# Fp8 mixing, layer norm, grouped top-4 routing, shared and routed experts

A Trainium2 kernel in raw Bass, and a series of changes to it. Each change is traced through the code, then its result is given.

The kernel runs five engine streams that are ordered only by counted semaphores. After a first pass that finds the fp8 scales, sixteen groups of 256 tokens go through an fp8 cross product, a masked residual, a layer norm and a shared gated expert, while the vector engine routes each token and Pool scatters its slots to `slot_dram`. Then 32 experts each gather up to 160 rows of `xn_dram`, apply a gated network and scatter-add the result into `out`. The matmul operands of the expert networks are fp16 pairs: a high part from the scalar engine (`ew_hi`, `et_hi`) and a remainder from the vector engine (`ew_lo`, `et_lo`). Groups and experts alternate between two buffers, and same-engine chains on the vector engine and Pool are ordered by semaphores that the engine raises and awaits itself.

## The inputs

The reference program's inputs, by name, type and shape:

~~~text
x: float32 [4, 1024, 1024]
ctx_2048: float32 [4, 1024, 1024]
mask_Bx1xS2_ff0: float32 [4, 1, 1024]
L0_ffn_router_w: float32 [32, 1024]
L0_ffn_e_bias: float32 [32]
L0_ffn_W_gate: float32 [32, 1024, 512]
L0_ffn_W_up: float32 [32, 1024, 512]
L0_ffn_W_down: float32 [32, 512, 1024]
L0_ffn_shared_gate: float32 [1024, 1024]
L0_ffn_shared_up: float32 [1024, 1024]
L0_ffn_shared_down: float32 [1024, 1024]
~~~

## The kernel

This version passes the check below. Parts that the changes do not touch are left out, as marked.

~~~python
from contextlib import ExitStack
import numpy as np
import concourse.bass as bass
from concourse import mybir
ALU = mybir.AluOpType
ACT = mybir.ActivationFunctionType
AX = mybir.AxisListType
F32 = mybir.dt.float32
F16 = mybir.dt.float16
BF16 = mybir.dt.bfloat16
I32 = mybir.dt.int32
U32 = mybir.dt.uint32
P = 128
LN_EPS = 1e-5
FP8_MAX = 448.0
EXPONENT_BITS = 0x7F800000
FP8_MIN_NORMAL = 2.0 ** -6
ROUNDER = 1.5 * 2.0 ** 20
X_SCALE = 2.0 ** 10
W_SCALE = 2.0 ** 4
H_SCALE = 2.0 ** -2
UP_PROJ = 1.0 / (X_SCALE * W_SCALE)
DOWN_PROJ = 1.0 / (H_SCALE * W_SCALE)
NO_SLOT = 1.0e6
ROUTED_SCALE = 2.5
def moe_kernel(nc, x, ctx_in, mask, router_t, e_bias, w_gate, w_up, w_down, sh_gate, sh_up, sh_down, out,
               xn_dram, slot_dram):
    T, D = x.shape
    E = router_t.shape[1]
    I = w_gate.shape[1]
    SI = sh_gate.shape[1]
    TOPK, NGRP, TOPG = 4, 8, 3
    EPG = E // NGRP
    C = -(-(5 * T) // (4 * E))
    HC = C // 2
    G = 256
    NT = G // P
    GROUPS = T // G
    KD = D // P
    KS = SI // P
    KI = I // P
    BATCH_TILES = 8
    HALF = 512
    CH = 4
    XCHUNKS = T // (CH * P)
    CCHUNKS = XCHUNKS - 2
    COLS = 2 * E
    with ExitStack() as stack:
        def sb(name, shape, dt):
            return stack.enter_context(nc.sbuf_tensor(name, shape, dt))
        def sem(name):
            return stack.enter_context(nc.semaphore(name))
        W = sb("W", [P, 49152], F16)
        BIG = sb("BIG", [P, 24576], BF16)
        X = sb("X", [P, 2 * NT * D], F32)
        FR = sb("FR", [P, 4096], F32)
        XT = sb("XT", [P, 2 * KD * G], F16)
        HH = sb("HH", [P, 2 * KS * G], F16)
        SG = sb("SG", [P, 5 * G], F32)
# ... lines 60 to 113 left out
        PS = [stack.enter_context(nc.psum_tensor(f"ps{i}", [P, 512], F32)) for i in range(8)]
        def wview(at, k, n):
            return W[:, at:at + k * n].rearrange("p (k n) -> p k n", k=k)
        SW = [[wview((2 * m + v) * 8192, 8, 1024) for v in range(2)] for m in range(3)]
        EW = [[[wview(b * 24576 + (2 * m + v) * 4096, KI if m == 2 else KD, D if m == 2 else I) for v in range(2)]
# ... lines 119 to 177 left out
        def wait(eng, s, value):
            if isinstance(value, int) and value <= 0:
                return
            eng.wait_ge(s, value)
        def settle(eng):
            eng.wait_ge(consts_ready, 2)
        def carry(engine, col):
            return engine.tensor_tensor(expo[:, col:col + 1], expo[:, 0:1], expo[:, 0:1], ALU.add)
        class Chain:
            def __init__(self, eng, s):
                self.eng, self.s, self.before, self.n = eng, s, 0, 0
            def do(self, ins):
                ins.then_inc(self.s, 1)
                self.n += 1
            def sync(self):
                self.eng.wait_ge(self.s, self.before + self.n)
            def link(self, ins):
                self.do(ins)
                self.sync()
            def close(self):
                self.before, self.n = self.before + self.n, 0
        SW_PIECES = [(m, kh, ih) for ih in range(2) for m in range(2) for kh in range(2)]
# ... lines 200 to 205 left out
        def rows(dram, start, count):
            return dram[bass.ds(start, count), :]
        block = stack.enter_context(nc.Block())
        @block.sync
        def _(sp):
# ... lines 211 to 252 left out
            def xn_stores(f):
                for j in range(NT):
                    wait(sp, a_xn, 2 * f + j + 1)
                    sp.dma_start(rows(xn_dram, f * G + j * P, P), xn[j]).then_inc(st_xn[j], 16)
            def group(g, r, front=True, ctx_piece=True):
                if front:
                    wait(sp, st_out[1 - r], (g + r) * 16)
                    x_load(g + 1, 1 - r)
                    wait(sp, p_xm, 2 * g + 2)
                    mask_load(g + 1)
                if ctx_piece:
                    for j in range(2):
                        wait(sp, d_cq, 2 * g + 8 - 1 + j)
                        sp.dma_start(ctx_ring[j], rows(ctx_in, (2 * g + 8 + j) * P, P)).then_inc(ld_ctx[j], 16)
                if front:
                    xn_stores(g + 1)
                for j in range(NT):
                    wait(sp, d_out, 4 * g + 2 * j + 2)
                    sp.dma_start(rows(out, g * G + j * P, P), xbuf[r][:, j, :]).then_inc(st_out[r], 16)
            xn_stores(0)
            with sp.Fori(0, 6) as pair:
                group(pair * 2, 0)
                group(pair * 2 + 1, 1)
            for g in range(12, GROUPS - 1):
                group(g, g % 2, ctx_piece=False)
            def ew_load(e, m):
                if m < 4:
                    src = rows((w_gate, w_up)[m // 2], e * D + (m % 2) * 512, 512)
                    dst = ew_stage[m].rearrange("p (k i) -> p k i", k=4)
                else:
                    src = rows(w_down, e * I + (m % 2) * 256, 256)
                    dst = ew_stage[m].rearrange("p (k i) -> p k i", k=2)
                sp.dma_start(dst, src.rearrange("(k p) i -> p k i", p=P)).then_inc(ld_ew[m], 16)
            sp.wait_ge(pe_xa, 4 * GROUPS)
            sp.wait_ge(p_xm, 2 * GROUPS)
            for m in range(6):
# ... lines 289 to 300 left out
        def _(pool):
# ... lines 302 to 321 left out
            for half in range(2):
                ch.link(gp.affine_select(out=sel[:, :], in_=sel[:, :], compare_op=ALU.not_equal, fill=1.0,
                                         base=-E * half, pattern=[[-1, E]], channel_multiplier=1))
            gp.tensor_copy(identb[:, :], identf[:, :]).then_inc(consts_ready, 2)
            for c in range(XCHUNKS):
                pool.wait_ge(ve1_ready, c + 1)
                gp.tensor_tensor(a1[:, c * CH:(c + 1) * CH], ve1[:, :], expo[:, 0:CH], ALU.pow).then_inc(rs1_ready, 1)
            for n in range(2):
                pool.wait_ge(amax_ready, n + 1)
                gp.partition_all_reduce(sc1[:, 4 * n + 1:4 * n + 2], sc1[:, 4 * n:4 * n + 1], P,
                                        bass.bass_isa.ReduceOp.max).then_inc(amax_all, 1)
            def pool_carry(before):
                wait(pool, p_carry, before)
                carry(gp, 2).then_inc(p_carry, 1)
            def add_mask(f, b):
                pool.wait_ge(ld_mask, 16 * f + 16)
                for j in range(NT):
                    pool.wait_ge(a_v, 2 * f + j + 1)
                    gp.tensor_tensor(xbuf[b][:, j, :], xbuf[b][:, j, :], mask_sb, ALU.add).then_inc(p_xm, 1)
            def rstd2(f):
                wait(pool, a_xn, 2 * f)
                for j in range(NT):
                    pool.wait_ge(d_var, 2 * f + j + 1)
                    gp.tensor_tensor(rs2[:, j:j + 1], ve2[:, j:j + 1], expo[:, 0:1], ALU.pow).then_inc(p_rs, 1)
            def fill_slots(g):
                pool.wait_ge(d_route, g + 1)
                pool_carry(g)
                for m in range(NT * TOPK):
                    gp.indirect_dma_start(out=slot_dram[:, :],
                                          out_offset=bass.IndirectOffsetOnAxis(ap=dest[:, m:m + 1], axis=0),
                                          in_=payload[:, m, :], in_offset=None,
                                          bounds_check=E * C - 1, oob_is_err=False).then_inc(st_slot, 16)
            add_mask(0, 0)
            rstd2(0)
            pool.wait_ge(st_init, 32)
            def group(g, r, front=True):
                if front:
                    add_mask(g + 1, 1 - r)
                    rstd2(g + 1)
                fill_slots(g)
            with pool.Fori(0, 6) as pair:
                group(pair * 2, 0)
                group(pair * 2 + 1, 1)
            for g in range(12, GROUPS):
                group(g, g % 2, front=g < GROUPS - 1)
            pool.wait_ge(ld_tab, 16)
            ch.do(gp.tensor_scalar(gidx[:, :], tab[:, :, 0], float(T - 1), None, ALU.min))
            ch.do(gp.tensor_copy(sidx[:, :], tab[:, :, 0]))
            ch.do(gp.tensor_scalar(wts[:, :], tab[:, :, 1], DOWN_PROJ, None, ALU.mult))
            ch.sync()
            ch.close()
            SLOT_STEPS = ch.before
            def cols(e):
                return bass.ds(e * 2, 2)
            def gather(e, b, step, carries):
                gp.tensor_copy(gix[:, 2 * b:2 * b + 2], gidx[:, cols(e)]).then_inc(pool_step, 1)
                pool.wait_ge(pool_step, step)
                pool_carry(carries)
                for blk in range(2):
                    gp.indirect_dma_start(out=xg[b][:, blk, :], out_offset=None, in_=xn_dram[:, :],
                                          in_offset=bass.IndirectOffsetOnAxis(ap=gix[:, 2 * b + blk:2 * b + blk + 1],
                                                                              axis=0),
                                          bounds_check=T - 1, oob_is_err=False).then_inc(ld_xg[b], 16)
            def scatter(e, b, step, carries):
                gp.tensor_copy(six[:, 2 * b:2 * b + 2], sidx[:, cols(e)]).then_inc(pool_step, 1)
                pool.wait_ge(pool_step, step)
                pool.wait_ge(x_y, e * 4 + 4)
                pool_carry(carries)
                for blk in range(2):
                    gp.indirect_dma_start(out=out[:, :],
                                          out_offset=bass.IndirectOffsetOnAxis(ap=six[:, 2 * b + blk:2 * b + blk + 1],
                                                                               axis=0),
                                          in_=ybuf[b][:, blk, :], in_offset=None, bounds_check=T + C - 1,
                                          oob_is_err=True, compute_op=ALU.add).then_inc(st_y[b], 16)
            for j in range(NT):
                pool.wait_ge(st_xn[j], 16 * GROUPS)
            pool.wait_ge(pe_xt, 4 * GROUPS)
            gather(0, 0, SLOT_STEPS + 1, GROUPS)
            gather(1, 1, SLOT_STEPS + 2, GROUPS + 1)
            for b in range(2):
                pool.wait_ge(st_out[b], 16 * GROUPS)
            def expert(e, b, more=True):
                steps = e * 2 + (SLOT_STEPS + 3)
                if b == 1:
                    pool.wait_ge(st_y[0], e * 16 + 16)
                else:
                    wait(pool, st_y[1], e * 16)
                carries = e * 4 + (GROUPS + 2)
                if not more:
                    steps = SLOT_STEPS + 2 * E + (e - (E - 2)) - 1
                    carries = 4 * (E - 2) + GROUPS + 2 + 2 * (e - (E - 2))
                pool_carry(carries)
                scatter(e, b, steps, carries + 1)
                if more:
                    pool.wait_ge(x_xt, e * 3 + 3)
                    pool_carry(carries + 2)
                    gather(e + 2, b, steps + 1, carries + 3)
            with pool.Fori(0, E // 2 - 1) as pair:
                expert(pair * 2, 0)
                expert(pair * 2 + 1, 1)
            expert(E - 2, 0, more=False)
            expert(E - 1, 1, more=False)
            for b in range(2):
                pool.wait_ge(st_y[b], 16 * E)
        @block.scalar
        def _(act):
            ac = nc.scalar
# ... lines 429 to 459 left out
            def xq_evac(f):
                wait(act, pe_xa, 4 * f)
                for j in range(NT):
                    act.wait_ge(pe_xq, 2 * f + j + 1)
# ... lines 464 to 466 left out
            def ln2(f, b):
                for j in range(NT):
                    act.wait_ge(d_nb, 2 * f + j + 1)
                    ac.activation(xn[j], xbuf[b][:, j, :], ACT.Identity, bias=nb2[:, j:j + 1],
                                  scale=rs2[:, j:j + 1]).then_inc(a_xn, 1)
            def xt_hi(f):
                for j in range(NT):
                    for h in range(2):
                        act.wait_ge(pe_xt, 4 * f + 2 * j + h + 1)
                        ac.activation(xT[0][:, 4 * h:4 * h + 4, j * P:(j + 1) * P],
                                      PS[6 + h][:, :].rearrange("p (k t) -> p k t", k=4), ACT.Copy,
                                      scale=X_SCALE).then_inc(a_xh, 1)
# ... lines 479 to 492 left out
            for n in range(8, 12):
                split_hi(n)
            def group(g, r, front=True, ctx_piece=True, weights=None):
                for ic in range(KS):
                    act.wait_ge(pe_gu, 8 * g + ic + 1)
                    wait(act, d_t, 8 * g + (ic - 1 if ic > 1 else 0))
                    ac.activation(sig[ic % 2], PS[ic % 2][:, 0:G], ACT.Sigmoid, scale=UP_PROJ).then_inc(a_sig, 1)
                    act.wait_ge(d_h, 8 * g + ic + 1)
                    if ic == 0:
                        wait(act, pe_dn, 4 * g)
                    ac.activation(hT[0][:, ic, :], h32[ic % 2], ACT.Copy).then_inc(a_hh, 1)
                    if ic == 0:
                        act.wait_ge(pe_lg, g + 1)
                        ac.activation(lg[:, :], logit_ps, ACT.Copy, scale=UP_PROJ).then_inc(a_lg, 1)
                    if ic == 1:
                        act.wait_ge(pe_lt, g + 1)
                        wait(act, d_route, g)
                        ac.activation(s_sb[:, :, :], score_ps.rearrange("p (t e) -> p t e", t=NT),
                                      ACT.Sigmoid).then_inc(a_sc, 1)
                        if front:
                            x_scaled(g + 1, 1 - r)
                    if ctx_piece and ic in (3, 4):
                        j = ic - 3
                        act.wait_ge(ld_ctx[j], 16 * g + 16)
                        ctx_scaled(ctx_ring[j])
                    if front and ic == 6:
                        xq_evac(g + 1)
                if weights:
                    weights()
                if front:
                    ln2(g + 1, 1 - r)
                    xt_hi(g + 1)
            act.wait_ge(rw_lo, 1)
            with act.Fori(0, 6) as pair:
                group(pair * 2, 0)
                group(pair * 2 + 1, 1)
            for g in range(12, GROUPS - 1):
                group(g, g % 2, ctx_piece=False)
            def ew_hi(e, b, m, first=False):
                act.wait_ge(ld_ew[m], e * 16 + 16)
                if first and m == 0:
                    act.wait_ge(pe_gu, 8 * GROUPS)
                if not first:
                    wait(act, x_gu if m < 4 else x_dn, e * 4 - 4)
                stage = ew_stage[m]
                if m < 4:
                    dst = EW[b][m // 2][0][:, (m % 2) * 4:(m % 2) * 4 + 4, :]
                    stage = stage.rearrange("p (k i) -> p k i", k=4)
                else:
                    dst = EW[b][2][0][:, (m % 2) * 2:(m % 2) * 2 + 2, :]
                    stage = stage.rearrange("p (k i) -> p k i", k=2)
                ac.activation(dst, stage, ACT.Copy, scale=W_SCALE).then_inc(x_hi, 1)
            def et_hi(e):
                for s in range(3):
                    k = 3 if s < 2 else 2
                    act.wait_ge(x_xt, e * 3 + (s + 1))
                    ac.activation(eT[0][:, 3 * s:3 * s + k, :],
                                  PS[(2, 3, 6)[s]][:, 0:k * C].rearrange("p (k t) -> p k t", k=k), ACT.Copy,
                                  scale=X_SCALE).then_inc(x_xh, 1)
            group(GROUPS - 1, 1, front=False, ctx_piece=False,
                  weights=lambda: [ew_hi(0, 0, m, first=True) for m in range(6)])
            et_hi(0)
            act.wait_ge(pe_dn, 4 * GROUPS)
            for b in range(2):
                act.wait_ge(st_out[b], 16 * GROUPS)
            def expert(e, b, more=True):
                for ic in range(KI):
                    act.wait_ge(x_gu, e * 4 + (ic + 1))
                    wait(act, x_t, e * 4 + (ic - 1 if ic > 1 else 0))
                    ac.activation(sig[ic % 2][:, 0:C], PS[ic % 2][:, 0:C], ACT.Sigmoid, scale=UP_PROJ).then_inc(x_sig, 1)
                    act.wait_ge(x_h, e * 4 + (ic + 1))
                    if ic == 0:
                        wait(act, x_dn, e * 4)
                    ac.activation(ehT[0][:, ic, :], h32[ic % 2][:, 0:C], ACT.Copy).then_inc(x_hh, 1)
                    if more:
                        ew_hi(e + 1, 1 - b, ic)
                if more:
                    et_hi(e + 1)
                for u in range(4):
                    blk, hf = u // 2, u % 2
                    if more and u in (0, 2):
                        ew_hi(e + 1, 1 - b, 4 + u // 2)
                    settle(act)
                    if u == 0:
                        wait(act, st_y[b], (e - b) * 16)
                    act.wait_ge(x_dn, e * 4 + (u + 1))
                    ac.activation(ybuf[b][:, blk, hf * HALF:(hf + 1) * HALF], PS[4 + u % 2][0:HC, :], ACT.Copy,
                                  scale=wts[:, bass.ds(e * 2 + blk, 1)]).then_inc(x_y, 1)
            with act.Fori(0, E // 2 - 1) as pair:
                expert(pair * 2, 0)
                expert(pair * 2 + 1, 1)
            expert(E - 2, 0)
            expert(E - 1, 1, more=False)
        @block.vector
        def _(dve):
            ve = nc.vector
            ch = Chain(dve, d_chain)
            dve.wait_ge(consts_ready, 2)
# ... lines 591 to 593 left out
            def abs_max(view, col):
                ins = ve.tensor_reduce(amax[:, col:col + 1], view, AX.X, ALU.max, apply_absolute_value=True)
                return ins
            def x_abs_max(c):
                dve.wait_ge(ln1_done, c + 1)
                abs_max(p1_slot[c % 4], c).then_inc(p1_done, 1)
            for c in range(XCHUNKS):
# ... lines 601 to 607 left out
                ch.sync()
                ve.tensor_scalar(ve1[:, :], mv1[:, :, 1], LN_EPS, None, ALU.add).then_inc(ve1_ready, 1)
                if c:
                    x_abs_max(c - 1)
# ... lines 612 to 615 left out
            dve.wait_ge(p1_done, XCHUNKS)
            ve.tensor_reduce(sc1[:, 0:1], amax[:, 0:XCHUNKS], AX.X, ALU.max).then_inc(amax_ready, 1)
            def ctx_abs_max(c):
                dve.wait_ge(ld_p1[c % 4], 16 * (c // 4 + 1))
# ... lines 620 to 627 left out
            def fp8_round(v, scratch, dst):
                ch.link(ve.tensor_scalar(v, v, FP8_MAX, -FP8_MAX, ALU.min, ALU.max))
                ch.link(ve.tensor_scalar(scratch.bitcast(I32), v.bitcast(I32), EXPONENT_BITS, None, ALU.bitwise_and))
                ch.link(ve.tensor_scalar(scratch, scratch, FP8_MIN_NORMAL, ROUNDER, ALU.max, ALU.mult))
                ch.link(ve.tensor_tensor(v, v, scratch, ALU.add))
                return ve.tensor_tensor(dst, v, scratch, ALU.subtract)
# ... lines 634 to 652 left out
            dve.wait_ge(p1_done, XCHUNKS + CCHUNKS)
            ve.tensor_reduce(sc1[:, 4:5], amax[:, XCHUNKS:], AX.X, ALU.max).then_inc(amax_ready, 1)
            fp8_scale(1)
            ve.tensor_tensor(sc1[:, 9:10], sc1[:, 3:4], sc1[:, 7:8], ALU.mult).then_inc(scales_ready, 1)
# ... lines 657 to 670 left out
            def residual(f, b):
                for j in range(NT):
                    dve.wait_ge(p_xm, 2 * f + j + 1)
                    for h in range(2):
                        at = xbuf[b][:, j, h * HALF:(h + 1) * HALF]
                        dve.wait_ge(pe_xa, 4 * f + 2 * j + h + 1)
                        ve.scalar_tensor_tensor(out=at, in0=PS[2 + h][:, :], scalar=sc1[:, 9:10], in1=at,
                                                op0=ALU.mult, op1=ALU.add).then_inc(d_x2, 1)
                    dve.wait_ge(d_x2, 4 * f + 2 * j + 2)
                    for h in range(2):
# ... lines 681 to 683 left out
                    ch.link(ve.bn_aggr(mv2[:, j, :], st2[:, j, :, :]))
                    ve.tensor_scalar(ve2[:, j:j + 1], mv2[:, j, 1:2], LN_EPS, None, ALU.add).then_inc(d_var, 1)
            def shift(f):
                for j in range(NT):
# ... lines 688 to 709 left out
            def route_picks(g):
                dve.wait_ge(a_sc, g + 1)
                ch.link(ve.tensor_tensor(sc[:, :, :], s_sb[:, :, :], bias_sb[:, :].unsqueeze(1).to_broadcast([P, NT, E]),
                                         ALU.add))
                q = sc[:, :, :].rearrange("p t (g i) -> p (t g) i", i=EPG)
                ch.do(ve.tensor_tensor(g_a[:, :], q[:, :, 0], q[:, :, 1], ALU.max))
                ch.do(ve.tensor_tensor(g_b[:, :], q[:, :, 2], q[:, :, 3], ALU.max))
                ch.do(ve.tensor_tensor(g_c[:, :], q[:, :, 0], q[:, :, 1], ALU.add))
                ch.do(ve.tensor_tensor(g_d[:, :], q[:, :, 2], q[:, :, 3], ALU.add))
                ch.sync()
                ch.do(ve.tensor_tensor(g_a[:, :], g_a[:, :], g_b[:, :], ALU.add))
                ch.do(ve.tensor_tensor(g_c[:, :], g_c[:, :], g_d[:, :], ALU.max))
                ch.sync()
                ch.do(ve.tensor_tensor(g_a[:, :], g_a[:, :], g_c[:, :], ALU.max))
                ga = g_a[:, :].rearrange("p (t g) -> p t g", t=NT)
                ch.sync()
                carry(ve, 1)
                for j in range(NT):
                    ch.do(ve.max(g_top[:, j, :], ga[:, j, :]))
                ch.sync()
                carry(ve, 1)
                for j in range(NT):
                    ch.do(ve.max_index(g_idx[:, j, :], g_top[:, j, :], ga[:, j, :]))
                ch.sync()
                ch.link(ve.tensor_copy(g_idf[:, :, :], g_idx[:, :, :]))
                ch.link(ve.tensor_tensor(g_eq[:, :, :, :],
                                         iota_e[:, 0:NGRP].unsqueeze(1).unsqueeze(1).to_broadcast([P, NT, TOPG, NGRP]),
                                         g_idf[:, :, 0:TOPG].unsqueeze(3).to_broadcast([P, NT, TOPG, NGRP]),
                                         ALU.is_equal))
                ch.link(ve.tensor_reduce(g_b[:, :].rearrange("p (t g) -> p t g", t=NT),
                                         g_eq[:, :, :, :].rearrange("p t k g -> p t g k"), AX.X, ALU.add))
                ch.link(ve.tensor_tensor(masked[:, :, :].rearrange("p t (g i) -> p (t g) i", i=EPG), q,
                                         g_b[:, :].unsqueeze(2).to_broadcast([P, NT * NGRP, EPG]), ALU.mult))
                ch.do(ve.tensor_scalar(masked[:, :, :], masked[:, :, :], 0.0, None, ALU.add))
                ch.sync()
                carry(ve, 1)
                for j in range(NT):
                    ch.do(ve.max(e_top[:, j, :], masked[:, j, :]))
                ch.sync()
                carry(ve, 1)
                for j in range(NT):
                    ch.do(ve.max_index(e_idx[:, j, :], e_top[:, j, :], masked[:, j, :]))
                ch.sync()
                ch.link(ve.tensor_copy(e_idf[:, :, :], e_idx[:, :, 0:TOPK]))
                ch.link(ve.tensor_tensor(e_eq[:, :, :, :],
                                         iota_e[:, :].unsqueeze(1).unsqueeze(1).to_broadcast([P, NT, TOPK, E]),
                                         e_idf[:, :, :].unsqueeze(3).to_broadcast([P, NT, TOPK, E]), ALU.is_equal))
                with nc.allow_low_precision(reason="zeros and ones"):
                    ve.tensor_reduce(picks[:, :, :], e_eq[:, :, :, :].rearrange("p t k e -> p t e k"), AX.X,
                                     ALU.add).then_inc(d_picks, 1)
                ch.link(ve.tensor_tensor(e_pr[:, :, :, :], e_eq[:, :, :, :],
                                         s_sb[:, :, :].unsqueeze(2).to_broadcast([P, NT, TOPK, E]), ALU.mult))
                ch.link(ve.tensor_reduce(r_w[:, :, :], e_pr[:, :, :, :], AX.X, ALU.add))
                ch.link(ve.tensor_reduce(r_den[:, :], r_w[:, :, :], AX.X, ALU.add))
                ch.link(ve.tensor_scalar(r_den[:, :], r_den[:, :], 1e-20, None, ALU.add))
                ch.link(ve.reciprocal(r_den[:, :], r_den[:, :]))
                ch.link(ve.tensor_tensor(r_w[:, :, :], r_w[:, :, :], r_den[:, :].unsqueeze(2).to_broadcast([P, NT, TOPK]),
                                         ALU.mult))
            def route_slots(g):
                dve.wait_ge(pe_pos, g + 1)
                ch.link(ve.tensor_tensor(e_pr[:, :, :, :], e_eq[:, :, :, :],
                                         pos_ps.unsqueeze(2).to_broadcast([P, NT, TOPK, E]), ALU.mult))
                ch.link(ve.tensor_reduce(r_pos[:, :, :], e_pr[:, :, :, :], AX.X, ALU.add))
                ch.do(ve.tensor_scalar(r_ge[:, :, :], r_pos[:, :, :], float(C), NO_SLOT, ALU.is_ge, ALU.mult))
                ch.do(ve.scalar_tensor_tensor(out=r_pos[:, :, :], in0=e_idf[:, :, :], scalar=float(C),
                                              in1=r_pos[:, :, :], op0=ALU.mult, op1=ALU.add))
                ch.do(ve.tensor_tensor(cum[:, :], cum[:, :], picks[:, 0, :], ALU.add))
                ch.sync()
                wait(dve, st_slot, g * (16 * NT * TOPK))
                ch.do(ve.tensor_tensor(dest[:, :].rearrange("p (t k) -> p t k", t=NT), r_pos[:, :, :], r_ge[:, :, :],
                                       ALU.add))
                ch.do(ve.tensor_scalar(payload[:, :, 1].rearrange("p (t k) -> p t k", t=NT), r_w[:, :, :],
                                       ROUTED_SCALE, None, ALU.mult))
                ch.do(ve.tensor_copy(payload[:, :, 0].rearrange("p (t k) -> p t k", t=NT),
                                     tokid[:, :].unsqueeze(2).to_broadcast([P, NT, TOPK])))
                ch.link(ve.tensor_tensor(cum[:, :], cum[:, :], picks[:, 1, :], ALU.add))
                ch.do(ve.tensor_scalar(tokid[:, :], tokid[:, :], float(G), None, ALU.add))
                ch.do(ve.tensor_copy(cumb[:, :], cum[:, :]))
                ch.sync()
                ve.tensor_copy(sc1[:, 10:11], sc1[:, 9:10]).then_inc(d_route, 1)
            def add_shared(g, r, u):
# ... lines 791 to 793 left out
                ve.scalar_tensor_tensor(out=at, in0=PS[4 + u % 2][:, :], scalar=DOWN_PROJ, in1=at, op0=ALU.mult,
                                        op1=ALU.add).then_inc(d_out, 1)
            def group(g, r, front=True, ctx_piece=True, weights=None):
                for ic in range(KS):
                    n = 8 * g + ic
                    bank = PS[ic % 2]
                    dve.wait_ge(a_sig, n + 1)
                    ve.scalar_tensor_tensor(out=gup, in0=bank[:, G:2 * G], scalar=H_SCALE * UP_PROJ * UP_PROJ,
                                            in1=sig[ic % 2], op0=ALU.mult, op1=ALU.mult).then_inc(d_t, 1)
                    dve.wait_ge(d_t, n + 1)
                    wait(dve, a_hh, 8 * g + (ic - 1 if ic > 1 else 0))
                    ve.tensor_tensor(h32[ic % 2], gup, bank[:, 0:G], ALU.mult).then_inc(d_h, 1)
                    if ic == 1:
                        route_picks(g)
                    if front and ic in (2, 3):
                        x_round(g + 1, ic - 2, M_main)
                    if ctx_piece and ic in (4, 5):
                        j = ic - 4
                        dve.wait_ge(a_cv, 2 * g + 8 + j + 1)
                        tile = (2 * g + 8 + j) & 15
                        wait(dve, pe_xa, (g >> 2) * 16)
                        fp8_round(ctx_ring[j], M_main, BIG[:, bass.ds(tile * D, D)]).then_inc(d_cq, 1)
                    if ic == 6:
                        route_slots(g)
                    dve.wait_ge(a_hh, n + 1)
                    ve.tensor_tensor(hT[1][:, ic, :], h32[ic % 2], hT[0][:, ic, :], ALU.subtract).then_inc(d_hl, 1)
                if front:
                    residual(g + 1, 1 - r)
                    shift(g + 1)
                if weights:
                    weights(0)
                add_shared(g, r, 0)
                if weights:
                    weights(1)
                add_shared(g, r, 1)
                if front:
                    xt_lo(g + 1, 0)
                if weights:
                    weights(2)
                add_shared(g, r, 2)
                if front:
                    xt_lo(g + 1, 1)
                if weights:
                    weights(3)
                add_shared(g, r, 3)
            ch.close()
            STEPS = GROUP_STEPS
            base = ch.before
            with dve.Fori(0, 6) as pair:
                for r in range(2):
                    ch.before, ch.n = pair * (2 * STEPS) + (base + r * STEPS), 0
                    group(pair * 2 + r, r)
                    assert ch.n == STEPS, ch.n
            ch.before, ch.n = base + 12 * STEPS, 0
            def ew_lo(e, b, m):
                dve.wait_ge(x_hi, e * 6 + (m + 1))
                stage = ew_stage[m]
                k = 4 if m < 4 else 2
                src = stage.rearrange("p (k i) -> p k i", k=k)
                cut = (slice(None), slice((m % 2) * k, (m % 2) * k + k), slice(None))
                hi, lo = EW[b][m // 2]
                ve.scalar_tensor_tensor(out=lo[cut], in0=src, scalar=W_SCALE, in1=hi[cut], op0=ALU.mult,
                                        op1=ALU.subtract).then_inc(x_lo, 1)
            def et_lo(e):
                for s in range(3):
                    k = 3 if s < 2 else 2
                    dve.wait_ge(x_xh, e * 3 + (s + 1))
                    ve.scalar_tensor_tensor(out=eT[1][:, 3 * s:3 * s + k, :],
                                            in0=PS[(2, 3, 6)[s]][:, 0:k * C].rearrange("p (k t) -> p k t", k=k),
                                            scalar=X_SCALE, in1=eT[0][:, 3 * s:3 * s + k, :], op0=ALU.mult,
                                            op1=ALU.subtract).then_inc(x_xl, 1)
            for g in range(12, GROUPS):
                last = g == GROUPS - 1
                group(g, g % 2, front=not last, ctx_piece=False,
                      weights=(lambda n: ew_lo(0, 0, n)) if last else None)
            ew_lo(0, 0, 4)
            ew_lo(0, 0, 5)
            et_lo(0)
            def expert(e, b, more=True):
                for ic in range(KI):
                    bank = PS[ic % 2]
                    dve.wait_ge(x_sig, e * 4 + (ic + 1))
                    ve.scalar_tensor_tensor(out=gup[:, 0:C], in0=bank[:, G:G + C], scalar=H_SCALE * UP_PROJ * UP_PROJ,
                                            in1=sig[ic % 2][:, 0:C], op0=ALU.mult, op1=ALU.mult).then_inc(x_t, 1)
                    dve.wait_ge(x_t, e * 4 + (ic + 1))
                    wait(dve, x_hh, e * 4 + (ic - 1 if ic > 1 else 0))
                    ve.tensor_tensor(h32[ic % 2][:, 0:C], gup[:, 0:C], bank[:, 0:C], ALU.mult).then_inc(x_h, 1)
                    dve.wait_ge(x_hh, e * 4 + (ic + 1))
                    ve.tensor_tensor(ehT[1][:, ic, :], h32[ic % 2][:, 0:C], ehT[0][:, ic, :],
                                     ALU.subtract).then_inc(x_hl, 1)
                    if more:
                        ew_lo(e + 1, 1 - b, ic)
                if more:
                    et_lo(e + 1)
                    ew_lo(e + 1, 1 - b, 4)
                    ew_lo(e + 1, 1 - b, 5)
            with dve.Fori(0, E // 2 - 1) as pair:
                expert(pair * 2, 0)
                expert(pair * 2 + 1, 1)
            expert(E - 2, 0)
            expert(E - 1, 1, more=False)
        @block.tensor
        def _(pe):
            te = nc.tensor
            def product(out_ps, weights, data, chunks, cols):
                (whi, wlo), (xhi, xlo) = weights, data
# ... lines 900 to 903 left out
            def down(out_ps, acts, weights, chunks, toks, cols):
                (hhi, hlo), (whi, wlo) = acts, weights
                steps = [(a, b, k) for k in range(chunks) for a, b in ((hhi, whi), (hhi, wlo), (hlo, whi))]
                for n, (a, b, k) in enumerate(steps):
                    ins = te.matmul(out_ps, a[:, k, toks], b[:, k, cols], start=n == 0, stop=n == len(steps) - 1)
                return ins
# ... lines 910 to 917 left out
            def cross(f):
# ... lines 919 to 922 left out
                for j in range(NT):
                    pe.wait_ge(a_xq, 2 * f + j + 1)
                    for h in range(2):
                        if j:
                            pe.wait_ge(d_x2, 4 * f + h + 1)
                        for k in range(KD):
                            ctx_at = (batch & 1) * (8 * D) + (k * D + h * HALF)
                            ins = te.matmul(PS[2 + h][:, :], xqT[:, k, j * P:(j + 1) * P], BIG[:, bass.ds(ctx_at, HALF)],
                                            start=k == 0, stop=k == KD - 1)
                        ins.then_inc(pe_xa, 1)
            def xt_transpose(f, j):
                pe.wait_ge(a_xn, 2 * f + j + 1)
                for h in range(2):
                    if j == 0:
                        pe.wait_ge(a_xq, 2 * f + h + 1)
                    else:
                        pe.wait_ge(d_xl, 4 * f + h + 1)
                    for k in range(4):
                        ins = te.transpose(PS[6 + h][:, k * P:(k + 1) * P], xn[j][:, (4 * h + k) * P:(4 * h + k + 1) * P],
                                           identf[:, :])
                    ins.then_inc(pe_xt, 1)
            def group(g, r, front=True):
                pe.wait_ge(d_xl, 4 * g + 4)
                for ic in range(KS):
                    wait(pe, d_h, 8 * g + (ic - 1 if ic > 1 else 0))
                    cols = slice(ic * P, (ic + 1) * P)
                    product(PS[ic % 2][:, 0:G], SW[0], xT, KD, cols)
                    product(PS[ic % 2][:, G:2 * G], SW[1], xT, KD, cols).then_inc(pe_gu, 1)
                    if ic == 0:
                        pe.wait_ge(d_x2, 4 * g + 4)
                        for k in range(KD):
                            for v in range(2):
                                ins = te.matmul(logit_ps, rw[:, k, :], xT[v][:, k, :], start=k + v == 0,
                                                stop=k == KD - 1 and v == 1)
                        ins.then_inc(pe_lg, 1)
                    if ic == 1:
                        pe.wait_ge(a_lg, g + 1)
                        for j in range(NT):
                            ins = te.matmul(score_ps[:, j * E:(j + 1) * E], lg[:, j * P:(j + 1) * P], sel[:, :],
                                            start=True, stop=True)
                        ins.then_inc(pe_lt, 1)
                    if ic == 5:
                        pe.wait_ge(d_picks, g + 1)
                        pe.wait_ge(a_sc, g + 1)
                        wait(pe, d_route, g)
                        te.matmul(pos_ps[:, 0, :], tri[:, :], picks[:, 0, :], start=True, stop=False)
                        te.matmul(pos_ps[:, 0, :], ones[:, :], cumb[:, :], start=False, stop=True)
                        te.matmul(pos_ps[:, 1, :], tri[:, :], picks[:, 1, :], start=True, stop=False)
                        te.matmul(pos_ps[:, 1, :], ones[:, :], picks[:, 0, :], start=False, stop=False)
                        te.matmul(pos_ps[:, 1, :], ones[:, :], cumb[:, :], start=False, stop=True).then_inc(pe_pos, 1)
                    if front and ic == 6:
                        xq_transpose(g + 1)
                if front:
                    cross(g + 1)
                pe.wait_ge(d_hl, 8 * g + 8)
                for u in range(4):
                    j, h = u // 2, u % 2
                    wait(pe, d_out, 4 * g + (u - 1 if u > 1 else 0))
                    if front and u in (2, 3):
                        xt_transpose(g + 1, u - 2)
                    down(PS[4 + u % 2][:, :], hT, SW[2], KS, slice(j * P, (j + 1) * P),
                         slice(h * HALF, (h + 1) * HALF)).then_inc(pe_dn, 1)
            pe.wait_ge(consts_ready, 2)
            xq_transpose(0)
            cross(0)
            xt_transpose(0, 0)
            xt_transpose(0, 1)
            pe.wait_ge(rw_lo, 1)
            pe.wait_ge(sw_lo, 12)
            with pe.Fori(0, 6) as pair:
                group(pair * 2, 0)
                group(pair * 2 + 1, 1)
            for g in range(12, GROUPS):
                group(g, g % 2, front=g < GROUPS - 1)
            def et_transpose(e, b):
                pe.wait_ge(ld_xg[b], (e - b) * 16 + 32)
                for s in range(3):
                    for k in range(3 if s < 2 else 2):
                        for blk in range(2):
# ... lines 1002 to 1009 left out
            pe.wait_ge(d_out, 4 * GROUPS)
            def expert(e, b, more=True):
                pe.wait_ge(x_lo, e * 6 + 4)
                pe.wait_ge(x_xl, e * 3 + 3)
                for ic in range(KI):
                    wait(pe, x_h, e * 4 + (ic - 1 if ic > 1 else 0))
                    cols = slice(ic * P, (ic + 1) * P)
                    product(PS[ic % 2][:, 0:C], EW[b][0], eT, KD, cols)
                    product(PS[ic % 2][:, G:G + C], EW[b][1], eT, KD, cols).then_inc(x_gu, 1)
                if more:
                    et_transpose(e + 1, 1 - b)
                pe.wait_ge(x_lo, e * 6 + 6)
                pe.wait_ge(x_hl, e * 4 + 4)
                for u in range(4):
                    blk, h = u // 2, u % 2
                    wait(pe, x_y, e * 4 + (u - 1 if u > 1 else 0))
                    down(PS[4 + u % 2][0:HC, :], ehT, EW[b][2], KI, slice(blk * HC, (blk + 1) * HC),
                         slice(h * HALF, (h + 1) * HALF)).then_inc(x_dn, 1)
            with pe.Fori(0, E // 2 - 1) as pair:
                expert(pair * 2, 0)
                expert(pair * 2 + 1, 1)
            expert(E - 2, 0)
            expert(E - 1, 1, more=False)
GROUP_STEPS = 62
def kernel(**inputs):
    import concourse.bacc as bacc
    from concourse.bass_utils import run_bass_kernel_spmd
    a = {k: np.asarray(v) for k, v in inputs.items()}
    T, D = 4096, 1024
# ... lines 1039 to 1053 left out
    for name, v in data.items():
        v = np.ascontiguousarray(v)
        arrays[f"in_{name}"] = v
        args.append(nc.dram_tensor(f"in_{name}", v.shape, mybir.dt.from_np(v.dtype), kind="ExternalInput").ap())
    args.append(nc.dram_tensor("out_rows", (T + 160, D), F32, kind="ExternalOutput").ap())
    args.append(nc.dram_tensor("xn_rows", (T, D), F32).ap())
    args.append(nc.dram_tensor("slots", (32 * 160, 2), F32).ap())
# ... lines 1061 to 1064 left out
~~~

## The check

Each version is built for the chip and then run in the instruction-level simulator with its race detector on. The run must end, and the outputs must be finite and agree with the reference within bounds. A version can fail by a data race (a PSUM bank conflict among them), a semaphore race, a deadlock, NaN or inf, wrong values, a read of memory that it has not written, or a refusal by the build. The simulator fills memory that was never written with NaN and refuses most reads of bytes that still belong to an earlier tile.

## Change 1, to the kernel above

~~~diff
--- before.py
+++ after.py
@@ -345,7 +345,7 @@
                     gp.tensor_tensor(rs2[:, j:j + 1], ve2[:, j:j + 1], expo[:, 0:1], ALU.pow).then_inc(p_rs, 1)
             def fill_slots(g):
                 pool.wait_ge(d_route, g + 1)
-                pool_carry(g)
+                carry(gp, 2)
                 for m in range(NT * TOPK):
                     gp.indirect_dma_start(out=slot_dram[:, :],
                                           out_offset=bass.IndirectOffsetOnAxis(ap=dest[:, m:m + 1], axis=0),
~~~

In `fill_slots`, the call `pool_carry(g)`, which waits on `p_carry` and increments it, becomes a bare `carry(gp, 2)` that does neither. Two things are to be checked: whether successive Pool writes of `expo[:, 2:3]` are ordered as the race detector requires, and whether `p_carry` reaches every value that the remaining `pool_carry` calls, starting with `gather(0, 0, SLOT_STEPS + 1, GROUPS)`, wait for.

`fill_slots(g)` writes `expo[:, 2:3]` once for each g from 0 to 15. Where `front` holds, `add_mask(g + 1, 1 - r)` is issued between two such writes and raises `p_xm`; `residual` awaits that before raising the `d_var` that `rstd2(g + 1)` awaits. Each Q7 core works in queue order, so the earlier write is finished by then.

Group 15 has `front` false. Between its write and that of `fill_slots(14)` stand only eight indirect DMAs and the wait for `d_route` 16. `route_slots(15)` awaits `st_slot`, but those increments come from the DMAs, not from the earlier write or from a later compute instruction on Pool. The two writes are unordered, a data race. On a chip this race alone would be harmless, since both store the same sum.

`p_carry` also stays at 0, while `gather(0, 0, SLOT_STEPS + 1, GROUPS)` waits for 16, which only `pool_carry` could supply. That deadlock stands later in Pool's stream, so the race is met first.

Verdict: it fails with a data race.

Result: the version failed with a data race.

~~~text
RaceCondition: Single-core race (core 0)
WRITE(expo) without proper synchronization with prior op WRITE(expo) which is Pool instruction #225, but this WRITE is only synchronized with Pool instructions through #224.
Prior Instruction I-626 :  PL TensorTensor wait:S[d_route]>=15 out=[dt.float32@expo_set+2:[[4, 128], [1, 1]]] in=[dt.float32@expo_set:[[4, 128], [1, 1]], dt.float32@expo_set:[[4, 128], [1, 1]]] op=AluOpType.add 
Current Instruction I-652 :  PL TensorTensor wait:S[d_route]>=16 out=[dt.float32@expo_set+2:[[4, 128], [1, 1]]] in=[dt.float32@expo_set:[[4, 128], [1, 1]], dt.float32@expo_set:[[4, 128], [1, 1]]] op=AluOpType.add 
~~~

## Change 2, to the kernel above

~~~diff
--- before.py
+++ after.py
@@ -386,7 +386,7 @@
                 gp.tensor_copy(six[:, 2 * b:2 * b + 2], sidx[:, cols(e)]).then_inc(pool_step, 1)
                 pool.wait_ge(pool_step, step)
                 pool.wait_ge(x_y, e * 4 + 4)
-                pool_carry(carries)
+                carry(gp, 2)
                 for blk in range(2):
                     gp.indirect_dma_start(out=out[:, :],
                                           out_offset=bass.IndirectOffsetOnAxis(ap=six[:, 2 * b + blk:2 * b + blk + 1],
~~~

In `scatter`, the call `pool_carry(carries)`, which waits on `p_carry` and increments it, becomes a bare `carry(gp, 2)`, and the `carries` argument goes unused. Two things are to be checked: whether `p_carry` reaches the values that the other `pool_carry` calls in `expert` and `gather` wait for, and whether each write of `expo[:, 2:3]` is ordered against the Pool writes of that column around it.

Sixteen `fill_slots` calls and two `gather` calls leave `p_carry` at 18. In `expert(0, 0)`, `carries` is 18, so `pool_carry(carries)` passes and makes it 19. `scatter` then issues its bare write and leaves `p_carry` as it is. `pool_carry(carries + 2)` waits for 20. Only `pool_carry` raises `p_carry`, always from Pool, and every further call stands behind this wait, so 19 is final.

`gather(2, 0, ...)` stands behind it as well. `ld_xg[0]` keeps the 32 of expert 0, while PE in `expert(1, 1)` calls `et_transpose(2, 0)` and waits for 64. The scalar engine then stops in `et_hi(2)` and the vector engine in `et_lo(2)`.

As for `expo[:, 2:3]`, the `six` copy follows the write of `pool_carry(18)` in the queue and raises `pool_step`, which Pool awaits before the bare write. Each core works in order, so those two writes are ordered. The next write is the one that is never issued. No race comes first, and the streams deadlock.

Verdict: it deadlocks.

Result: the version deadlocked.

~~~text
DeadlockException: Deadlock detected!
simulate(): machine quiescent with 40 timeline(s) still parked — deadlock:
  core 0 I-1705: parked on SemWait { wait: SyncWait { sync_type: semaphore, id: 185, ant_name: Some("x_xt"), wait_mode: sem_ge_reg, wait_value: None, wait_reg: Some("Activation_tmp_1702") }, receive_overhead_ns: 8 }
  core 0 I-1707: parked on DeviceAcquire { device: Engine { engine: Activation, component: WAIT_STAGE }, role: OTHER, parts: DeviceParts { mask: 65535, mode: 0 } }
  core 0 I-3896: parked on SemWait { wait: SyncWait { sync_type: semaphore, id: 191, ant_name: Some("x_xh"), wait_mode: sem_ge_reg, wait_value: None, wait_reg: Some("DVE_tmp_3893") }, receive_overhead_ns: 7 }
[cut]
~~~

## Change 3, to the kernel above

~~~diff
--- before.py
+++ after.py
@@ -720,14 +720,13 @@
                 ch.do(ve.tensor_tensor(g_a[:, :], g_a[:, :], g_b[:, :], ALU.add))
                 ch.do(ve.tensor_tensor(g_c[:, :], g_c[:, :], g_d[:, :], ALU.max))
                 ch.sync()
-                ch.do(ve.tensor_tensor(g_a[:, :], g_a[:, :], g_c[:, :], ALU.max))
+                ch.link(ve.tensor_tensor(g_a[:, :], g_a[:, :], g_c[:, :], ALU.max))
                 ga = g_a[:, :].rearrange("p (t g) -> p t g", t=NT)
-                ch.sync()
-                carry(ve, 1)
+                settle(dve)
                 for j in range(NT):
                     ch.do(ve.max(g_top[:, j, :], ga[:, j, :]))
                 ch.sync()
-                carry(ve, 1)
+                settle(dve)
                 for j in range(NT):
                     ch.do(ve.max_index(g_idx[:, j, :], g_top[:, j, :], ga[:, j, :]))
                 ch.sync()
@@ -740,13 +739,12 @@
                                          g_eq[:, :, :, :].rearrange("p t k g -> p t g k"), AX.X, ALU.add))
                 ch.link(ve.tensor_tensor(masked[:, :, :].rearrange("p t (g i) -> p (t g) i", i=EPG), q,
                                          g_b[:, :].unsqueeze(2).to_broadcast([P, NT * NGRP, EPG]), ALU.mult))
-                ch.do(ve.tensor_scalar(masked[:, :, :], masked[:, :, :], 0.0, None, ALU.add))
-                ch.sync()
-                carry(ve, 1)
+                ch.link(ve.tensor_scalar(masked[:, :, :], masked[:, :, :], 0.0, None, ALU.add))
+                settle(dve)
                 for j in range(NT):
                     ch.do(ve.max(e_top[:, j, :], masked[:, j, :]))
                 ch.sync()
-                carry(ve, 1)
+                settle(dve)
                 for j in range(NT):
                     ch.do(ve.max_index(e_idx[:, j, :], e_top[:, j, :], masked[:, j, :]))
                 ch.sync()
~~~

In `route_picks`, the four `carry(ve, 1)` instructions become `settle(dve)` waits on `consts_ready`, and two `ch.do` and `ch.sync` pairs become `ch.link`. Two things are to be checked: whether each `ve.max` and `ve.max_index` starts only after its inputs in `g_a`, `g_top`, `masked` and `e_top` have landed, and whether `ch.n` still equals `GROUP_STEPS` for every group.

`ch.do` attaches one increment to an instruction, `ch.sync` waits for `before + n`, and `ch.link` is the two together. The last maximum into `g_a` is now a link, so DVE has awaited it before the first `ve.max`. The two `ve.max` that fill `g_top` are `ch.do` calls, and the `ch.sync` after their loop awaits both before `ve.max_index`. `masked` is finished by its link, and `e_top` by the sync after its two `ve.max`.

The Trainium skill (VectorE: DVE Perf Modes) lists the semaphore alone as enough against a stale same-engine read, so the dropped instruction between wait and read supplied no order that is needed. `settle(dve)` waits for `consts_ready` 2, which DVE already awaited at its start, so it cannot block.

`carry(ve, 1)` was never handed to `ch`, so its removal takes nothing from `n`. Each rewritten pair counted one, and each link counts one. `route_picks` adds 29 either way, the group total stays at 62, and each `ch.before` still matches `d_chain`.

Verdict: it passes the check.

Result: the version passed the check.

## Change 4, to the kernel above

~~~diff
--- before.py
+++ after.py
@@ -270,7 +270,9 @@
                     wait(sp, d_out, 4 * g + 2 * j + 2)
                     sp.dma_start(rows(out, g * G + j * P, P), xbuf[r][:, j, :]).then_inc(st_out[r], 16)
             xn_stores(0)
-            with sp.Fori(0, 6) as pair:
+            group(0, 0)
+            group(1, 1)
+            with sp.Fori(1, 6) as pair:
                 group(pair * 2, 0)
                 group(pair * 2 + 1, 1)
             for g in range(12, GROUPS - 1):
@@ -359,7 +361,9 @@
                     add_mask(g + 1, 1 - r)
                     rstd2(g + 1)
                 fill_slots(g)
-            with pool.Fori(0, 6) as pair:
+            group(0, 0)
+            group(1, 1)
+            with pool.Fori(1, 6) as pair:
                 group(pair * 2, 0)
                 group(pair * 2 + 1, 1)
             for g in range(12, GROUPS):
@@ -416,7 +420,9 @@
                     pool.wait_ge(x_xt, e * 3 + 3)
                     pool_carry(carries + 2)
                     gather(e + 2, b, steps + 1, carries + 3)
-            with pool.Fori(0, E // 2 - 1) as pair:
+            expert(0, 0)
+            expert(1, 1)
+            with pool.Fori(1, E // 2 - 1) as pair:
                 expert(pair * 2, 0)
                 expert(pair * 2 + 1, 1)
             expert(E - 2, 0, more=False)
@@ -523,7 +529,9 @@
                     ln2(g + 1, 1 - r)
                     xt_hi(g + 1)
             act.wait_ge(rw_lo, 1)
-            with act.Fori(0, 6) as pair:
+            group(0, 0)
+            group(1, 1)
+            with act.Fori(1, 6) as pair:
                 group(pair * 2, 0)
                 group(pair * 2 + 1, 1)
             for g in range(12, GROUPS - 1):
@@ -564,21 +572,23 @@
                     if ic == 0:
                         wait(act, x_dn, e * 4)
                     ac.activation(ehT[0][:, ic, :], h32[ic % 2][:, 0:C], ACT.Copy).then_inc(x_hh, 1)
-                    if more:
+                    if more and ic < 3:
                         ew_hi(e + 1, 1 - b, ic)
                 if more:
                     et_hi(e + 1)
                 for u in range(4):
                     blk, hf = u // 2, u % 2
-                    if more and u in (0, 2):
-                        ew_hi(e + 1, 1 - b, 4 + u // 2)
+                    if more and u != 2:
+                        ew_hi(e + 1, 1 - b, (3, 4, None, 5)[u])
                     settle(act)
                     if u == 0:
                         wait(act, st_y[b], (e - b) * 16)
                     act.wait_ge(x_dn, e * 4 + (u + 1))
                     ac.activation(ybuf[b][:, blk, hf * HALF:(hf + 1) * HALF], PS[4 + u % 2][0:HC, :], ACT.Copy,
                                   scale=wts[:, bass.ds(e * 2 + blk, 1)]).then_inc(x_y, 1)
-            with act.Fori(0, E // 2 - 1) as pair:
+            expert(0, 0)
+            expert(1, 1)
+            with act.Fori(1, E // 2 - 1) as pair:
                 expert(pair * 2, 0)
                 expert(pair * 2 + 1, 1)
             expert(E - 2, 0)
@@ -811,7 +821,7 @@
                         j = ic - 4
                         dve.wait_ge(a_cv, 2 * g + 8 + j + 1)
                         tile = (2 * g + 8 + j) & 15
-                        wait(dve, pe_xa, (g >> 2) * 16)
+                        wait(dve, pe_xa, 4 * g + 4)
                         fp8_round(ctx_ring[j], M_main, BIG[:, bass.ds(tile * D, D)]).then_inc(d_cq, 1)
                     if ic == 6:
                         route_slots(g)
@@ -839,7 +849,9 @@
             ch.close()
             STEPS = GROUP_STEPS
             base = ch.before
-            with dve.Fori(0, 6) as pair:
+            group(0, 0)
+            group(1, 1)
+            with dve.Fori(1, 6) as pair:
                 for r in range(2):
                     ch.before, ch.n = pair * (2 * STEPS) + (base + r * STEPS), 0
                     group(pair * 2 + r, r)
@@ -867,7 +879,6 @@
                 group(g, g % 2, front=not last, ctx_piece=False,
                       weights=(lambda n: ew_lo(0, 0, n)) if last else None)
             ew_lo(0, 0, 4)
-            ew_lo(0, 0, 5)
             et_lo(0)
             def expert(e, b, more=True):
                 for ic in range(KI):
@@ -881,13 +892,17 @@
                     dve.wait_ge(x_hh, e * 4 + (ic + 1))
                     ve.tensor_tensor(ehT[1][:, ic, :], h32[ic % 2][:, 0:C], ehT[0][:, ic, :],
                                      ALU.subtract).then_inc(x_hl, 1)
-                    if more:
-                        ew_lo(e + 1, 1 - b, ic)
+                    if ic == 0:
+                        ew_lo(e, b, 5)
+                    elif more and ic < 3:
+                        ew_lo(e + 1, 1 - b, ic - 1)
                 if more:
                     et_lo(e + 1)
-                    ew_lo(e + 1, 1 - b, 4)
-                    ew_lo(e + 1, 1 - b, 5)
-            with dve.Fori(0, E // 2 - 1) as pair:
+                    for m in range(2, 5):
+                        ew_lo(e + 1, 1 - b, m)
+            expert(0, 0)
+            expert(1, 1)
+            with dve.Fori(1, E // 2 - 1) as pair:
                 expert(pair * 2, 0)
                 expert(pair * 2 + 1, 1)
             expert(E - 2, 0)
@@ -989,7 +1004,9 @@
             xt_transpose(0, 1)
             pe.wait_ge(rw_lo, 1)
             pe.wait_ge(sw_lo, 12)
-            with pe.Fori(0, 6) as pair:
+            group(0, 0)
+            group(1, 1)
+            with pe.Fori(1, 6) as pair:
                 group(pair * 2, 0)
                 group(pair * 2 + 1, 1)
             for g in range(12, GROUPS):
@@ -1025,7 +1042,9 @@
                     wait(pe, x_y, e * 4 + (u - 1 if u > 1 else 0))
                     down(PS[4 + u % 2][0:HC, :], ehT, EW[b][2], KI, slice(blk * HC, (blk + 1) * HC),
                          slice(h * HALF, (h + 1) * HALF)).then_inc(x_dn, 1)
-            with pe.Fori(0, E // 2 - 1) as pair:
+            expert(0, 0)
+            expert(1, 1)
+            with pe.Fori(1, E // 2 - 1) as pair:
                 expert(pair * 2, 0)
                 expert(pair * 2 + 1, 1)
             expert(E - 2, 0)
~~~

The first two groups and experts are peeled out of the loops, some `ew_hi` and `ew_lo` calls move later, and one `pe_xa` wait becomes `4 * g + 4`. Two things are to be checked: whether `x_hi` and `x_lo` still count the pieces in the order their waiters assume, and whether PE reaches `4 * g + 4` on `pe_xa` without needing DVE to pass that wait.

ACT issues `ew_hi` for expert e + 1 with pieces 0, 1, 2 at `ic` 0 to 2 and 3, 4, 5 at `u` 0, 1, 3: six increments in piece order, as `e * 6 + (m + 1)` assumes. DVE takes pieces 0 to 4 of expert 0 before `et_lo(0)` and piece 5 at `ic == 0` of `expert(0, 0)`. Each expert then takes the next one's 0 and 1 at `ic` 1 and 2 and 2 to 4 after `et_lo`; its own piece 5 does not depend on `more`. So `e * 6 + 4` and `e * 6 + 6` on PE mean what they did. Piece 5 follows `ic` 0, whose product PE issues before its `e * 6 + 6` wait, so the later call closes no cycle.

At `ic` 4 DVE has already awaited `a_sig` 8g + 5. That sigmoid awaited `pe_gu` 8g + 5, a product issued after `cross(g)`. The Trainium skill (TensorE: Matmul & The Clock Gate) says matmuls complete in program order, and each `cross` raises `pe_xa` four times, so 4g + 4, which is at least the old `(g >> 2) * 16`, is already reached.

Peeling keeps every index. DVE's two peeled groups count 124, and the loop starts at `pair` 1 with `base` + 124.

Verdict: it passes the check.

Result: the version passed the check.

## Change 5, on top of change 4

~~~diff
--- before.py
+++ after.py
@@ -572,7 +572,7 @@
                     if ic == 0:
                         wait(act, x_dn, e * 4)
                     ac.activation(ehT[0][:, ic, :], h32[ic % 2][:, 0:C], ACT.Copy).then_inc(x_hh, 1)
-                    if more and ic < 3:
+                    if more:
                         ew_hi(e + 1, 1 - b, ic)
                 if more:
                     et_hi(e + 1)
~~~

In the scalar engine's `expert`, `ew_hi(e + 1, 1 - b, ic)` now runs for every `ic` instead of the first three, while the calls in the `u` loop stay. Two things are to be checked: whether each `x_hi` value that `ew_lo` waits for means its own piece `m` is written, and whether every `ew_hi` read of `ew_stage[3]` precedes the reload of that stage.

In ACT's `expert(0, 0)` the `ic` loop now issues pieces 0 to 3 of expert 1, and `(3, 4, None, 5)[u]` adds 3, 4 and 5. `x_hi` rises seven times. Values 7 to 10 still stand for pieces 0 to 3, but 11, awaited by `ew_lo(1, 1, 4)`, is raised by the second copy of piece 3.

That copy reads `ew_stage[3]` when value 10 may already have released `ew_lo(1, 1, 3)`. Its own wait, `ld_ew[3]` at 32, stays true across a reload, so it does not hold the read ahead of one.

The destination decides first. Both calls write `EW[1][1][0][:, 4:8, :]`, a view of `W`. Before the first copy ACT awaited `x_h` 4, which covers its work through the `ic` 3 sigmoid. Afterwards it awaits only `x_xt`, for transposes that PE issues ahead of its `x_lo` 6 wait, and a load count already at 32. Neither reports the first copy, so the second write races with it. Equal copies alone would not harm a chip; the miscount, which takes effect once the second copy completes, would.

Verdict: it fails with a data race.

Result: the version failed with a data race.

~~~text
RaceCondition: Single-core race (core 0)
WRITE(W) without proper synchronization with prior op WRITE(W) which is Activation instruction #546, but this WRITE is only synchronized with Activation instructions through #544.
Prior Instruction I-1882 : ACT Activation wait:S[ld_ew3]>=32 out=[dt.float16@W_set+34816:[[49152, 128], [1, 2048]]] in=[dt.float32@BIG_set+6144:[[12288, 128], [1, 2048]], 0, 16, 0] func=ActivationFunctionType.Copy  update:S[x_hi]++1
Current Instruction I-1890 : ACT Activation wait:S[ld_ew3]>=32 out=[dt.float16@W_set+34816:[[49152, 128], [1, 2048]]] in=[dt.float32@BIG_set+6144:[[12288, 128], [1, 2048]], 0, 16, 0] func=ActivationFunctionType.Copy  update:S[x_hi]++1
~~~

## Change 6, on top of change 4

~~~diff
--- before.py
+++ after.py
@@ -849,9 +849,7 @@
             ch.close()
             STEPS = GROUP_STEPS
             base = ch.before
-            group(0, 0)
-            group(1, 1)
-            with dve.Fori(1, 6) as pair:
+            with dve.Fori(0, 6) as pair:
                 for r in range(2):
                     ch.before, ch.n = pair * (2 * STEPS) + (base + r * STEPS), 0
                     group(pair * 2 + r, r)
@@ -879,6 +877,7 @@
                 group(g, g % 2, front=not last, ctx_piece=False,
                       weights=(lambda n: ew_lo(0, 0, n)) if last else None)
             ew_lo(0, 0, 4)
+            ew_lo(0, 0, 5)
             et_lo(0)
             def expert(e, b, more=True):
                 for ic in range(KI):
~~~

On the vector engine, the group loop takes back its first two groups as `dve.Fori(0, 6)`, and `ew_lo(0, 0, 5)` is called before `et_lo(0)`. Two things are to be checked: whether `ch.before` matches the count of `d_chain` at the start of every group, and whether each `x_lo` value awaited elsewhere, such as `e * 6 + 4` on PE, means that the pieces it stands for are written.

DVE sets `ch.before` to `pair * (2 * STEPS) + (base + r * STEPS)` for each group. Pair 0 gives `base` and `base` + 62, pair 5 ends at `base` + 744, and the line after the loop sets exactly `base + 12 * STEPS`. The chain counts hold.

`ew_lo(0, 0, 5)` now runs before `et_lo(0)`, while `expert(0, 0)` still calls it at `ic == 0`. The first call raises `x_lo` to 6, so PE's 4 and 6 for expert 0 are true. But `ew_stage[5]` is one buffer, which `ew_load(1, 5)` overwrites for expert 1, and `x_lo` is the only semaphore that `ew_lo` raises: its 6 declares the stage consumed. The second call then reads that stage again. It waits only for `x_hi` 6, which implies `ld_ew[5]` 16, the load of expert 0. Read and reload are unordered, a data race that could mix expert 1's weights into expert 0's remainder.

The extra increment is a second fault: `x_lo` 10 leaves piece 3 of expert 1 unwritten. That value comes only later in `expert(0, 0)`.

Verdict: it fails with a data race.

Result: the version failed with a data race.

~~~text
RaceCondition: Single-core race (core 0)
READ(BIG) without proper synchronization with prior op WRITE(BIG) that updates ld_ew5 to 32, but this READ only waited on ld_ew5 >= 16. The prior op is SDMA packets on HWDGE queue of SP (qSPDynamicHW) engines 0,1,2,3,4,5,6,7,8,9,10,11,12,13,14,15 (#166 on engine 0).
Prior Instruction I-406 :  SP DMACopy out=[dt.float32@BIG_set+10240:[[12288, 128], [1024, 2], [1, 1024]], R64[SP_bcreg0_lo:SP_bcreg0_hi]] in=[dt.float32@in_w_down_set:R[SP_tmp_404][[1024, 128], [131072, 2], [1, 1024]], R64[SP_bcreg0_lo:SP_bcreg0_hi]] queue=qSPDynamicHW mode=Copy oob_is_err=True cce_op=AluOpType.bypass single_packet=False ant_dge_precooked=True  update:S[ld_ew5]+=16
[cut]
~~~
